# A change to a kernel

A Trainium2 kernel in raw Bass. Each change is traced through the code before it is run; then its result is given, and at the end why.

## The inputs

From the reference program:

~~~python
kernel_name = 'mk_hybrid_d1_jaxref_r4_37da21'
~~~

The reference program's inputs, by name, type and shape:

~~~text
L0_attn_a_x: float32 [2, 2048, 256]
L0_attn_a_Wqkv: float32 [256, 192]
L0_attn_a_Wout: float32 [64, 256]
L0_attn_a_bout: float32 [256]
L0_attn_b_Wq: float32 [256, 256]
L0_attn_b_bq: float32 [256]
L0_attn_b_Wk: float32 [256, 256]
L0_attn_b_bk: float32 [256]
L0_attn_b_Wv: float32 [256, 256]
L0_attn_b_bv: float32 [256]
L0_attn_b_Wo: float32 [256, 256]
L0_attn_b_bo: float32 [256]
L0_ffn_ln_gamma: float32 [256]
L0_ffn_ln_beta: float32 [256]
L0_ffn_abel_w: float32 [256, 256]
L0_ffn_abel_b: float32 [256]
L0_ffn_moe_gate_w: float32 [256, 8]
L0_ffn_moe_gate_b: float32 [8]
L0_ffn_ew1: float32 [8, 256, 512]
L0_ffn_eb1: float32 [8, 512]
L0_ffn_ew2: float32 [8, 512, 256]
L0_ffn_eb2: float32 [8, 256]
L0_ffn_gens: float32 [3, 256, 256]
L0_ffn_gc_w: float32 [512, 1]
L0_ffn_gc_b: float32 [1]
~~~

## The kernel

This version passes the check below. Parts that the changes do not touch are left out, as marked.

~~~python
from contextlib import ExitStack
import concourse.bass as bass
from concourse import mybir
F32, BF16, I32 = mybir.dt.float32, mybir.dt.bfloat16, mybir.dt.int32
ACT, ALU, AX = mybir.ActivationFunctionType, mybir.AluOpType, mybir.AxisListType
P = 128
EPS = 1e-5
BANK = 512
LOWEST = -3.0e38
def build(nc, d, out):
    B, N, C = d["L0_attn_a_x"].shape
    HD = d["L0_attn_a_Wout"].shape[0]
    E, _, H = d["L0_ffn_ew1"].shape
# ... lines 14 to 17 left out
    NT = T // P
    BT = N // P
    KC = C // P
    HC = H // P
    GT = BANK // P
    NG = NT // GT
    SLOTS = 2 * T // P + E - 1
    REGION = T + P
    CW = C + 2
    WORK = 7176
    ROUTE = 672
    QROW = 32
    ctx = ExitStack()
    with ctx:
        def sb(name, shape, dt=F32):
            return ctx.enter_context(nc.sbuf_tensor(name, shape, dt))
        taken = []
        def sem(name):
            taken.append(nc.alloc_semaphore(name))
            return taken[-1]
# ... lines 38 to 41 left out
        xs = sb("xs", [P, NT, C])
        xh = sb("xh", [P, NT, CW])
# ... lines 44 to 57 stand in the diff
        wvo = sb("wvo", [P, KC, C])
        qbias = sb("qbias", [P, KC])
        ident = sb("ident", [P, P])
        identb = sb("identb", [P, P], BF16)
        causal = sb("causal", [P, P], BF16)
        tri = sb("tri", [P, P], BF16)
        onesb = sb("onesb", [P, P], BF16)
        onesf = sb("onesf", [1, P])
# ... lines 66 to 72 left out
        ctxm = sb("ctxm", [HD + 1, B, C])
        wout = sb("wout", [HD, C])
        hmask = sb("hmask", [HD, HD])
        work = sb("work", [P, WORK])
        bank = ctx.enter_context(nc.psum_tensor("bank", [P, 8, BANK], F32))
        xg = nc.dram_tensor("slots_in", (E * REGION + P, CW), F32).ap()
        yg = nc.dram_tensor("results", (2 * T + 2 * P, CW), F32).ap()
        x_in = sem("x_in")
        class Arena:
            def __init__(self, flat):
                self.flat, self.at = flat, 0
            def take(self, *shape, dt=F32, rows=P):
                n = 1
                for s in shape:
                    n *= s
                w = n if dt in (F32, I32) else (n + 1) // 2
                v = self.flat[0:rows, self.at:self.at + w]
                self.at += w
                assert self.at <= self.flat.shape[1], self.at
                if dt != F32:
                    v = v.bitcast(dt)
                if len(shape) == 2:
                    v = v.rearrange("p (a b) -> p a b", a=shape[0])
                if len(shape) == 3:
                    v = v.rearrange("p (a b c) -> p a b c", a=shape[0], b=shape[1])
                return v
# ... lines 99 to 104 stand in the diff
            return bank[:, b:b + n, :].rearrange("p a b -> p (a b)")
        def copy(eng, o, i, scale=1.0):
# ... lines 107 to 132 stand in the diff
            gsum = a2.take(NROT * KC)
            gmx, gall = a2.take(1), a2.take(1)
            thr = a2.take(24)
            cmp = a2.take(24)
            sf, scf, scale = a2.take(1), a2.take(1), a2.take(1)
            sqi = a2.take(1, dt=I32)
            ki = a2.take(24, dt=I32)
            ei, bi = a2.take(E, dt=I32), a2.take(E, dt=I32)
            ti, ri, zi = a2.take(NT, dt=I32), a2.take(NT, dt=I32), a2.take(1, dt=I32)
            ji = a2.take(SLOTS, dt=I32)
            w_small, w_ew, w_gens, w_proj = sem("w_small"), sem("w_ew"), sem("w_gens"), sem("w_proj")
            zero_ok, zeroed = sem("zero_ok"), sem("blank_tile")
            consts, iotas, order = sem("consts"), sem("iotas"), sem("pool_order")
            bsel_ok, beta_mm, row_ok = sem("bsel_ok"), sem("beta_mm"), sem("row_ok")
            dve = sem("dve_order")
            g_mx, g_all, A_ok, AT_ps, AT_ok = sem("g_mx"), sem("g_all"), sem("A_ok"), sem("AT_ps"), sem("AT_ok")
# ... lines 149 to 155 stand in the diff
            with nc.Block() as block:
                @block.sync
                def _(sp):
                    one = lambda k: d[k].rearrange("(o n) -> o n", o=1)
                    colv = lambda k: d[k].rearrange("(c p) -> p c", p=P)
                    chunked = lambda k: d[k].rearrange("(c p) n -> p c n", p=P)
# ... lines 162 to 171 stand in the diff
                        sp.dma_start(o, i, allow_slow_non_contiguous=True).then_inc(w_small, 16)
                    for h in range(2):
# ... lines 174 to 179 stand in the diff
                    for c in range(HC):
                        sp.dma_start(ew2[:, c, :, :], d["L0_ffn_ew2"][:, c * P:(c + 1) * P, :].rearrange("e p h -> p e h")
                                     ).then_inc(w_ew, 16)
                    sp.wait_ge(zero_ok, 2)
                    sp.dma_start(xg[E * REGION:E * REGION + P, :], zero[:]).then_inc(zeroed, 16)
                    sp.wait_ge(zeroed, 16)
                @block.gpsimd
                def _(pool):
                    n = 0
                    def then(ins):
                        nonlocal n
                        n += 1
                        ins.then_inc(order, 1)
                        pool.wait_ge(order, n)
# ... lines 194 to 197 left out
                    select(ident[:], [[-1, P]], 0, 1, ALU.not_equal, 1.0).then_inc(consts, 1)
# ... lines 199 to 207 left out
                    select(causal[:], [[-1, P]], 0, 1, ALU.is_ge, LOWEST).then_inc(consts, 1)
# ... lines 209 to 216 left out
                    pool.memset(onesf[:], 1.0).then_inc(consts, 1)
# ... lines 218 to 230 left out
                def _(v):
                    n = 0
                    def then(ins):
                        nonlocal n
                        n += 1
                        ins.then_inc(dve, 1)
                        v.wait_ge(dve, n)
                    def parts(o, src, width, rows):
                        r, q = rem[0:rows, 0:width], p2[0:rows, 0:width]
                        then(v.tensor_copy(o[0:rows, :], src))
                        then(v.tensor_tensor(r, src, o[0:rows, :], ALU.subtract))
                        then(v.tensor_copy(q, r))
                        then(v.tensor_copy(o[QROW:QROW + rows, :], q))
                        then(v.tensor_tensor(r, r, q, ALU.subtract))
                        then(v.tensor_copy(o[2 * QROW:2 * QROW + rows, :], r))
# ... lines 246 to 259 left out
                    v.wait_ge(w_gens, 16)
# ... lines 261 to 271 left out
                    for m in range(NROT):
                        v.tensor_scalar(A[:, m], gens[:, m], scale, None, ALU.mult).then_inc(A_ok, 1)
                    v.wait_ge(A_ok, NROT)
                    v.wait_ge(consts, 2)
                    for m in range(NROT):
                        v.scalar_tensor_tensor(X[:, m], A[:, m], 1.0 / HORNER, eye, ALU.mult, ALU.add).then_inc(X_ok, 1)
                    for s, k in enumerate(range(HORNER - 1, 0, -1)):
                        for m in range(NROT):
                            v.wait_ge(horner_ps, NROT * s + m + 1)
                            v.scalar_tensor_tensor(X[:, m], bank[:, m, :].rearrange("p (c j) -> p c j", c=KC), 1.0 / k, eye,
                                                   ALU.mult, ALU.add).then_inc(X_ok, 1)
# ... lines 283 to 290 left out
                    v.wait_ge(rot_Y, 2)
                    v.tensor_copy(R, bank[:, 7, :].rearrange("p (c j) -> p c j", c=KC)).then_inc(rot_ok, 1)
# ... lines 293 to 316 stand in the diff
                    for o, k in zip(w4, "qkvo"):
                        act.dma_start(o, d[f"L0_attn_b_W{k}"].rearrange("(c p) n -> p c n", p=P)).then_inc(w_proj, 16)
                    for q in range(4):
                        ts = slice(q * NT // 4, (q + 1) * NT // 4)
# ... lines 321 to 323 left out
                    act.dma_start(wout[:], d["L0_attn_a_Wout"]).then_inc(x_in, 16)
                    for b in range(B):
                        act.dma_start(ctxm[HD:HD + 1, b, :], d["L0_attn_a_bout"].rearrange("(o n) -> o n", o=1)).then_inc(x_in, 16)
                    for m in range(NROT):
                        act.wait_ge(AT_ps, m + 1)
                        copy(act, AT[:, m], bank[:, m, :].rearrange("p (c j) -> p c j", c=KC)).then_inc(AT_ok, 1)
                    act.wait_ge(s_ok, 1)
                    s = act.value_load(sqi[0:1, 0:1], min_val=1, max_val=24)
                    with act.Fori(0, s) as i:
                        for m in range(NROT):
                            act.wait_ge(sq_T, i * NROT + (m + 1))
                            copy(act, AT[:, m], bank[:, m, :].rearrange("p (c j) -> p c j", c=KC)).then_inc(ET_ok, 1)
                    for q in range(2):
                        act.wait_ge(rot_T, q + 1)
                        copy(act, AT[:, 0], bank[:, 0, :].rearrange("p (c j) -> p c j", c=KC)).then_inc(rot_TS, 1)
                    act.wait_ge(at_ps, 1)
                    copy(act, wa[:], bank[:, 0, :].rearrange("p (c j) -> p c j", c=KC), C ** -0.5).then_inc(at_ok, 1)
                    act.wait_ge(at_ps, 2)
                    copy(act, woT, bank[:, 1, :].rearrange("p (c j) -> p c j", c=KC)).then_inc(at_ok, 1)
                    act.wait_ge(at_ps, 3)
# ... lines 344 to 354 stand in the diff
                        for kc in range(KC):
                            for ic in range(KC):
                                last = pe.transpose(bank[:, b, kc * C + ic * P:kc * C + (ic + 1) * P],
                                                    src[:, ic, kc * P:(kc + 1) * P], ident[:])
# ... lines 359 to 394 left out
                    pe.wait_ge(w_ew, 16 * (KC + HC))
                    pe.wait_ge(bsel_ok, 1)
                    for e in range(E):
                        for c in range(KC):
# ... lines 399 to 408 stand in the diff
                    product(0, wq, wk).then_inc(at_ps, 1)
                    transposed(1, wo, 0).then_inc(at_ps, 1)
# ... lines 411 to 414 left out
                    for j in range(KC):
                        for c in range(KC):
                            last = pe.matmul(bank[:, 6, j:j + 1], wk[:, c, j * P:(j + 1) * P], bqc[:, c:c + 1],
                                             start=(j == 0 and c == 0), stop=(c == KC - 1), skip_group_check=True)
# ... lines 419 to 421 left out
                    for c in range(KC):
                        last = pe.transpose(bank[:, 0, c * E:(c + 1) * E], eb2s[:, c * P:(c + 1) * P], ident[0:E, 0:E])
                    last.then_inc(eb2_T, 1)
                    pe.wait_ge(eb2_TS, 1)
# ... lines 426 to 449 stand in the diff
        class Norm:
            def __init__(self, name, arena):
                self.st = [arena.take(GT, 6) for _ in range(2)]
                self.sum = [arena.take(GT) for _ in range(2)]
                self.dif, self.m2, self.var = arena.take(GT), arena.take(GT), arena.take(GT)
                self.arg = [arena.take(2, GT) for _ in range(2)]
                self.root = [arena.take(2, GT) for _ in range(2)]
                self.stats_ok, self.sums_ok = sem(name + "_stats"), sem(name + "_sums")
                self.var_ok, self.arg_ok, self.root_ok = sem(name + "_var"), sem(name + "_arg"), sem(name + "_root")
            def statistics(self, v, n, tiles):
                u = n % 2
                st, dif, m2, var = self.st[u], self.dif, self.m2, self.var
                for t in range(GT):
                    v.bn_stats(st[:, t, :], tiles[:, t, :]).then_inc(self.stats_ok, 1)
# ... lines 464 to 466 left out
                v.tensor_tensor(m2, st[:, :, 2], st[:, :, 5], ALU.add).then_inc(self.sums_ok, 1)
                v.wait_ge(self.sums_ok, 3 * (n + 1))
                v.scalar_tensor_tensor(dif, dif, 0.25, dif, ALU.mult, ALU.mult).then_inc(self.var_ok, 1)
                v.wait_ge(self.var_ok, 2 * n + 1)
                v.scalar_tensor_tensor(var, m2, 1.0 / C, dif, ALU.mult, ALU.add).then_inc(self.var_ok, 1)
                v.wait_ge(self.var_ok, 2 * n + 2)
                v.tensor_scalar(self.arg[u][:, 0, :], var, EPS, None, ALU.add).then_inc(self.arg_ok, 1)
                v.tensor_scalar(self.arg[u][:, 1, :], var, 1.0 + EPS, EPS * EPS, ALU.mult, ALU.add).then_inc(self.arg_ok, 1)
# ... lines 475 to 488 left out
        def context():
            a = Arena(flat(ab))
            ln = [a.take(GT, C) for _ in range(2)]
            lnT = [a.take(KC, BANK) for _ in range(2)]
            vs = [a.take(GT, HD) for _ in range(2)]
# ... lines 494 to 496 left out
            cm = [a.take(HD, rows=HD) for _ in range(B)]
            nrm = Norm("a", a)
            nb_ok, ln_ok, lnT_ps, lnT_ok = sem("a_nb"), sem("a_ln"), sem("a_lnT_ps"), sem("a_lnT")
            kvq_ps, vq_ok, kmax_ok, ksh_ok = sem("a_kvq_ps"), sem("a_vq"), sem("a_kmax"), sem("a_kshift")
# ... lines 501 to 506 stand in the diff
                    pool.memset(work[HD:HD + 1, 0:T], 1.0).then_inc(ones_ok, 1)
                    pool.wait_ge(ones_ok, 1)
                    for g in range(NG):
                        nrm.roots(pool, g)
                @block.vector
                def _(v):
                    v.wait_ge(x_in, 16 * 8)
                    for g in range(NG + 1):
                        if g < NG:
# ... lines 516 to 522 left out
                            for t in range(GT):
                                v.tensor_scalar(ln[u][:, t, :], xs[:, g * GT + t, :], nrm.root[u][:, 0, t:t + 1],
                                                nb[u][:, t:t + 1], ALU.mult, ALU.add).then_inc(ln_ok, 1)
                        if g >= 1:
# ... lines 527 to 533 left out
                            after(v, ctx_ps, h - 1)
# ... lines 535 to 537 left out
                            v.tensor_reduce(ksum, ks[u], AX.X, ALU.add).then_inc(ksum_ok, 1)
                            v.wait_ge(ksum_ok, 2 * h + 1)
# ... lines 540 to 556 stand in the diff
                            after(act, ctx_ps, h - 1)
                            copy(act, qT[0:HD, h * BANK:(h + 1) * BANK], bank[0:HD, 5, :]).then_inc(vq_ok, 1)
# ... lines 559 to 579 stand in the diff
                            after(pe, ksh_ok, h)
                            after(pe, vq_ok, 2 * h)
                            for t in range(GT):
                                for c in range(KC):
                                    pe.matmul(bank[:, 4, t * 2 * HD:(t + 1) * 2 * HD], lnT[u][:, c, t * P:(t + 1) * P],
                                              wqkv[:, c, HD:3 * HD], start=(c == 0), stop=(c == KC - 1))
                            for c in range(KC):
# ... lines 587 to 605 stand in the diff
            nrm = Norm(f"f{r}", a)
            nb = [a.take(2, GT) for _ in range(2)]
# ... lines 608 to 619 stand in the diff
            cmpn, cmpt, weight = rt.take(E, NT), rt.take(SLOTS, E - 1), rt.take(SLOTS, E - 1)
            tf, row, used = rt.take(SLOTS), rt.take(SLOTS), rt.take(SLOTS)
# ... lines 622 to 625 left out
            x = Arena(flat(xh))
            xr = [x.take(CW) for _ in range(RING)]
            xrT = [x.take(KC, P) for _ in range(2)]
            hid = [x.take(H) for _ in range(2)]
            hidT = [x.take(HC, P) for _ in range(2)]
            yr = [x.take(CW) for _ in range(RING)]
            junk = x.take(C)
            back = [x.take(1, dt=I32) for _ in range(RING)]
            cb = Arena(flat(xh))
# ... lines 635 to 641 stand in the diff
            tails_ok, padded, texp_ok, scat = s("tails"), s("padded"), s("texp"), s("scattered")
            x_ld = [s(f"x_loaded{k}") for k in range(RING)]
# ... lines 644 to 647 left out
            z_ok, ez_ok, gate_ok, y2_ok, xab_ok, y1_ok, x2_ok, o_st = (
                s("z"), s("ez"), s("gate"), s("y2"), s("xab"), s("y1"), s("x2"), s("stored"))
# ... lines 650 to 655 stand in the diff
                    step(j, j % RING, j // RING)
                with eng.Fori(0, TURNS) as i:
# ... lines 658 to 665 left out
            with nc.Block() as block:
                @block.vector
                def _(v):
                    n = 0
                    def then(ins):
                        nonlocal n
                        n += 1
                        ins.then_inc(dve, 1)
                        v.wait_ge(dve, n)
# ... lines 675 to 682 left out
                    def normalise(g):
# ... lines 684 to 691 left out
                        for t in range(GT):
                            v.tensor_scalar(xh[:, g * GT + t, 0:C], xs[:, g * GT + t, :], nrm.root[u][:, 1, t:t + 1],
                                            nb[u][:, 1, t:t + 1], ALU.mult, ALU.add).then_inc(xh_ok, 1)
                    eb = eidx[:].unsqueeze(1).to_broadcast([P, GT, E])
                    def best(src, m, i, onehot):
                        then(v.tensor_reduce(m, src, AX.X, ALU.max))
                        then(v.tensor_tensor(eq, src, cols(m, E), ALU.is_ge))
                        then(v.tensor_tensor(cand, eq, eb, ALU.mult))
# ... lines 700 to 713 stand in the diff
                        then(v.tensor_reduce(csum, cnt[g % 2].rearrange("p t e -> p e t"), AX.X, ALU.add))
                        v.tensor_tensor(run[(g + 1) % 2], run[g % 2], csum, ALU.add).then_inc(run_ok, 1)
# ... lines 716 to 722 stand in the diff
                        then(v.tensor_reduce(posf, mine, AX.X, ALU.add))
                        v.tensor_copy(slot[:, :, tiles(g)], posf).then_inc(slot_ok, 1)
                    then(v.memset(run[0], 0.0))
                    statistics(0)
                    for g in range(NG + 2):
# ... lines 728 to 755 left out
                    v.tensor_copy(trow, row).then_inc(texp_ok, 1)
# ... lines 757 to 791 left out
                    v.wait_ge(gelu_ok, NG)
# ... lines 793 to 801 left out
                    def large(g, t, dense):
# ... lines 803 to 808 left out
                        else:
                            v.wait_ge(y2_ok, i + 1)
                            v.scalar_tensor_tensor(q[:, t, 0, 0:C], q[:, t, 0, 0:C], gw2[g % 2][:, t, 0:1], q[:, t, 1, 0:C],
                                                   ALU.mult, ALU.add).then_inc(y1_ok, 1)
                    for g in range(NG + 1):
                        u = g % 2
                        if g < NG:
# ... lines 816 to 836 left out
                            v.tensor_tensor(gw2[u], wts[:, tiles(g), :], cols(gate[u], 2), ALU.mult).then_inc(gate_ok, 1)
                            v.tensor_tensor(shut[u], z[u], gate[u], ALU.mult).then_inc(gate_ok, 1)
# ... lines 839 to 850 left out
                def _(pool):
                    nrm.roots(pool, 0)
                    for g in range(NG + 2):
                        if g + 1 < NG:
                            nrm.roots(pool, g + 1)
                        if g >= 2:
                            pool.wait_ge(rows_ok, 2 * (g - 1))
                            pool.wait_ge(slot_ok, g - 1)
                            for t in range((g - 2) * GT, (g - 1) * GT):
                                for k in range(2):
                                    pool.indirect_dma_start(out=xg, out_offset=bass.IndirectOffsetOnAxis(ap=slot[:, k, t:t + 1], axis=0),
                                                            in_=xh[:, t, :], in_offset=None).then_inc(scat, 16)
# ... lines 863 to 869 left out
                def _(sp):
                    sp.wait_ge(tails_ok, 1)
                    for e in range(E):
                        at = sp.value_load(tails[0:1, e:e + 1], min_val=e * REGION, max_val=e * REGION + T)
                        sp.dma_start(xg[bass.ds(at, P), :], zero[:]).then_inc(padded, 16)
                    sp.wait_ge(texp_ok, 2)
                    sp.wait_ge(padded, 16 * E)
                    sp.wait_ge(scat, 16 * 2 * NT)
                    def fetch(j, k):
                        at = sp.value_load(trow[0:1, j:j + 1] if isinstance(j, int) else trow[0:1, bass.ds(j, 1)],
                                           min_val=0, max_val=E * REGION)
                        sp.dma_start(xr[k % RING], xg[bass.ds(at, P), :]).then_inc(x_ld[k % RING], 16)
                    def step(j, k, turn):
                        if not isinstance(j, int) or j + RING < SLOTS:
                            sp.wait_ge(back_ok, j + 1)
# ... lines 885 to 888 left out
                    sp.wait_ge(y_st, 16 * SLOTS)
                    y = yg[0:2 * T, :].rearrange("(t p k) c -> p t (k c)", p=P, k=2)
                    for g in range(NG):
                        after(sp, x2_ok, g - RING + 1)
                        sp.dma_start(res[g % RING].rearrange("p t k c -> p t (k c)"), y[:, tiles(g), :]).then_inc(y_ld[g % RING], 16)
                    if r == 1:
                        o = out.rearrange("b (n p) c -> p (b n) c", p=P)
                        for g in range(NG):
                            sp.wait_ge(x2_ok, g + 1)
                            sp.dma_start(o[:, tiles(g), :], xs[:, tiles(g), :]).then_inc(o_st, 16)
                        sp.wait_ge(o_st, 16 * NG)
                @block.scalar
                def _(act):
                    for g in range(NG + 1):
                        if g < NG:
                            act.wait_ge(xT_ps, g + 1)
                            after(act, ab_ps, g - 1)
                            copy(act, xT[g % 2].rearrange("p c n -> p (c n)"), psum(2, 2)).then_inc(xT_ok, 1)
                            act.wait_ge(xh_ok, GT * (g + 1))
                            for t in range(GT):
                                act.activation(xs[:, g * GT + t, :], xs[:, g * GT + t, :], ACT.Identity, scale=c1[g % 2][:, t:t + 1],
# ... lines 910 to 916 stand in the diff
                    def copy_y(j, k, turn):
                        act.wait_ge(dn_ps, j + 1)
                        after(act, y_st, 16 * (j - RING + 1))
                        copy(act, yr[k % RING][:, 0:C], bank[:, 6 + k % 2, 0:C]).then_inc(y_ok, 1)
                    def step(j, k, turn):
                        act.wait_ge(up_ps, j + 1)
                        after(act, hidT_ps, j - 1)
                        act.activation(hid[k % 2], bank[:, 2 + k % 2, :], ACT.Gelu).then_inc(hid_ok, 1)
# ... lines 925 to 939 left out
                def _(pe):
                    def attend(g):
                        after(pe, x1_ok, 2 * g)
                        for t in range(GT):
                            last = pe.matmul(bank[:, t // 2, (t % 2) * C:(t % 2 + 1) * C],
# ... lines 945 to 971 stand in the diff
                        for t in range(GT - 1):
                            m = GT - 1 - t
                            last = pe.matmul(o[:, t + 1:, :], onesb[:], cnt[g % 2][:, t:t + 1, :].to_broadcast([P, m, E]),
                                             start=False, stop=(t == GT - 2), skip_group_check=True)
# ... lines 976 to 979 left out
                    for g in range(NG + 2):
                        if g >= 2:
                            rank(g - 2)
                        if g < NG:
                            pe.wait_ge(xh_ok, GT * (g + 1))
                            after(pe, xT_ok, g)
                            for c in range(KC):
                                for t in range(GT):
                                    last = pe.transpose(bank[:, 2 + c, t * P:(t + 1) * P], xh[:, g * GT + t, c * P:(c + 1) * P],
# ... lines 989 to 1000 stand in the diff
                        return pe.value_load(texp[0:1, j:j + 1] if isinstance(j, int) else texp[0:1, bass.ds(j, 1)],
                                             min_val=0, max_val=E - 1)
                    def turn_x(j, k, turn):
                        pe.wait_ge(x_ld[k % RING], turn * 16 + 16)
                        after(pe, xrT_ok, j - 1)
                        for c in range(KC):
                            last = pe.transpose(bank[:, k % 2, c * P:(c + 1) * P], xr[k % RING][:, c * P:(c + 1) * P], ident[:])
# ... lines 1008 to 1040 left out
        def attention():
            a = Arena(flat(xh))
            lnT, qpT = a.take(KC, N), a.take(KC, N)
            a2 = Arena(flat(ab))
# ... lines 1045 to 1047 left out
            ln = [w.take(GT, C) for _ in range(2)]
# ... lines 1049 to 1052 left out
            nb_ok, ln_ok, lnT_ps, lnT_ok = sem("b_nb"), sem("b_ln"), sem("b_lnT_ps"), sem("b_lnT")
            qv_ps, q_ok, v_ok = sem("b_qv_ps"), sem("b_q"), sem("b_v")
            sc_ps, max_ok, exp_ok = sem("b_sc_ps"), sem("b_max"), sem("b_exp")
            pT_ps, pT_ok, pv_ok, inv_ok, x3_ok = sem("b_pT_ps"), sem("b_pT"), sem("b_pv"), sem("b_inv"), sem("b_x3")
            GB = NG // B
# ... lines 1058 to 1063 left out
            with nc.Block() as block:
# ... lines 1065 to 1069 left out
                def _(v):
                    for b in range(B):
                        for g in range(b * GB, (b + 1) * GB):
# ... lines 1073 to 1075 left out
                            v.scalar_tensor_tensor(nb[u], nrm.sum[u], -0.5, nrm.root[u][:, 0, :], ALU.mult, ALU.mult).then_inc(nb_ok, 1)
                            v.wait_ge(nb_ok, g + 1)
                            after(v, lnT_ps, g - 1)
                            for t in range(GT):
                                v.tensor_scalar(ln[u][:, t, :], xs[:, g * GT + t, :], nrm.root[u][:, 0, t:t + 1],
                                                nb[u][:, t:t + 1], ALU.mult, ALU.add).then_inc(ln_ok, 1)
                        for i in range(BT + 1):
                            n = b * BT + i
                            if i < BT:
                                v.wait_ge(sc_ps, n + 1)
                                v.tensor_reduce(nmax[:, i:i + 1], psum(0, 4)[:, 0:(i + 1) * P], AX.X, ALU.max, negate=True).then_inc(max_ok, 1)
                            if i >= 1:
# ... lines 1088 to 1091 left out
                                v.scalar_tensor_tensor(xs[:, n - 1, :], bank[:, 6 + (n - 1) % 2, 0:C], rinv[:, i - 1:i], xs[:, n - 1, :],
                                                       ALU.mult, ALU.add).then_inc(x3_ok, 1)
                @block.scalar
                def _(act):
                    for b in range(B):
                        after(act, pv_ok, weighed(b * BT))
                        for g in range(b * GB, (b + 1) * GB + 1):
                            l = g - b * GB
                            if l < GB:
                                act.wait_ge(lnT_ps, g + 1)
                                copy(act, lnT[:, :, l * BANK:(l + 1) * BANK], bank[:, 0:2, :]).then_inc(lnT_ok, 1)
                            if l >= 1:
# ... lines 1104 to 1107 left out
                                copy(act, val[:, (l - 1) * GT:l * GT, :].rearrange("p t c -> p (t c)"), psum(4, 2)).then_inc(v_ok, 1)
                        for i in range(BT + 1):
                            n = b * BT + i
                            if i >= 1:
                                for c in range((i - 1) // GT + 1):
# ... lines 1113 to 1116 left out
                                    copy(act, pT[k % 2][:, 0:wd], bank[:, 4 + k % 2, 0:wd]).then_inc(pT_ok, 1)
# ... lines 1118 to 1123 left out
                def _(pe):
                    def scores(b, i):
                        n = b * BT + i
                        if i == 0:
                            pe.wait_ge(q_ok, KC * GB * (b + 1))
                            pe.wait_ge(v_ok, GB * (b + 1))
# ... lines 1130 to 1161 left out
                    for b in range(B):
                        for g in range(b * GB, (b + 1) * GB + 1):
# ... lines 1164 to 1174 left out
                            if l >= 1:
                                h, m = g - 1, l - 1
                                pe.wait_ge(lnT_ok, h + 1)
# ... lines 1178 to 1222 left out
~~~

## The check

Each version is built for the chip and then run in the instruction-level simulator with its race detector on. The run must end, and the outputs must be finite and agree with the reference within bounds. A version can fail by a data race, a semaphore race, a deadlock, NaN or inf, wrong values, a read of memory that it has not written, or a refusal by the build. The simulator fills memory that was never written with NaN and refuses most reads of bytes that still belong to an earlier tile. The race detector takes semaphore waits and drains, with what follows from them, as order. Queue order serves between TensorE's matmuls and transposes, except in the row-tile case below; on another engine it does not order a compute instruction's write after an earlier compute instruction's read, whatever the distance. It also counts as data races, when nothing orders them, two engines on one PSUM bank and 32-partition quadrant, reads included; two matmuls from different row tiles of one tiling mode into one bank and quadrant; and two Pool instructions in which different Q7 cores both read or both write the same 16 partitions, the cores being counted from each operand's start partition. A wait on an engine's compute instruction covers its earlier compute instructions. Most reads of SBUF or PSUM bytes last written under another tensor's name are refused, padding included.

## Change 1, to the kernel above

~~~diff
--- before.py
+++ after.py
@@ -44,14 +44,12 @@
         ab = sb("ab", [P, NT, C])
         ew1 = sb("ew1", [P, KC, E, H])
         ew2 = sb("ew2", [P, HC, E, C])
-        abw = sb("abw", [P, KC, C])
-        gw = sb("gw", [P, KC, E])
+        abw = sb("abw", [P, KC, C + E])
         gcw = sb("gcw", [P, 2, C])
         gcb = sb("gcb", [P, 1])
-        gateb = sb("gateb", [1, E])
         eb1p = sb("eb1p", [2 * QROW + E, H], BF16)
         eb2p = sb("eb2p", [2 * QROW + E, C], BF16)
-        abbp = sb("abbp", [2 * QROW + 1, C], BF16)
+        abbp = sb("abbp", [2 * QROW + 1, C + E], BF16)
         vbp = sb("vbp", [2 * QROW + 1, C], BF16)
         sel = sb("sel", [2 * QROW + E, E, P], BF16)
         wa = sb("wa", [P, KC, C])
@@ -99,6 +97,7 @@
         def flat(t):
             return t[:].rearrange("p a b -> p (a b)")
         wqkv = flat(ab)[:, NT * C - KC * 3 * HD:].rearrange("p (c n) -> p c n", c=KC)
+        R = flat(xh)[:, 0:KC * C].rearrange("p (c j) -> p c j", c=KC)
         def cols(view, bc):
             return view.unsqueeze(len(view.shape)).to_broadcast(list(view.shape) + [bc])
         def psum(b, n=1):
@@ -107,26 +106,25 @@
             return eng.activation(o, i, ACT.Copy, scale=scale)
         def weights():
             a = Arena(flat(xh))
+            a.take(KC, C)
             gens = a.take(NROT, KC, C)
             A = a.take(NROT, KC, C)
             AT = a.take(NROT, KC, C)
             X = a.take(NROT, KC, C)
             eye = a.take(KC, C)
-            R = a.take(KC, C)
             w = work[:]
             a2 = Arena(w)
             a3 = Arena(flat(ab)[:, NT * C // 2:])
             w4 = [a3.take(KC, C) for _ in range(4)]
             woT = a2.take(KC, C)
-            ew2T = [a2.take(KC, H) for _ in range(2)]
             bsel = a2.take(KC, E * E)
             gam, bet = a2.take(KC), a2.take(KC)
             bqc, bvc = a2.take(KC), a2.take(KC)
             eb2s = a2.take(C, rows=E)
             eb2T = a2.take(KC, E)
             eb1s = a2.take(H, rows=E)
-            row = a.take(3, C, rows=1)
-            grow = a2.take(E, rows=1)
+            row = a2.take(2, C, rows=1)
+            frow = a2.take(C + E, rows=1)
             rem = a2.take(H, rows=E)
             rem2 = a2.take(C, rows=E)
             p2 = a2.take(H, rows=E, dt=BF16)
@@ -149,7 +147,6 @@
             horner_ps, X_ok, s_ok = sem("horner_ps"), sem("X_ok"), sem("s_ok")
             sq_T, ET_ok, sq_Y = sem("sq_T"), sem("ET_ok"), sem("sq_Y")
             rot_T, rot_TS, rot_Y, rot_ok = sem("rot_T"), sem("rot_TS"), sem("rot_Y"), sem("rot_ok")
-            fold_T, fold_TS, fold_Y, fold_ok = sem("fold_T"), sem("fold_TS"), sem("fold_Y"), sem("fold_ok")
             eb2_T, eb2_TS, eb2_Y = sem("eb2_T"), sem("eb2_TS"), sem("eb2_Y")
             at_ps, at_ok, vb_ok = sem("at_ps"), sem("at_ok"), sem("vb_ok")
             HORNER = 10
@@ -162,10 +159,10 @@
                     small = [
                         (gam, colv("L0_ffn_ln_gamma")), (bet, colv("L0_ffn_ln_beta")),
                         (bqc, colv("L0_attn_b_bq")), (bvc, colv("L0_attn_b_bv")),
-                        (abw[:], chunked("L0_ffn_abel_w")), (gw[:], chunked("L0_ffn_moe_gate_w")),
+                        (abw[:, :, 0:C], chunked("L0_ffn_abel_w")), (abw[:, :, C:], chunked("L0_ffn_moe_gate_w")),
                         (eb1s, d["L0_ffn_eb1"]), (eb2s, d["L0_ffn_eb2"]),
-                        (row[:, 0, :], one("L0_ffn_abel_b")), (row[:, 1, :], one("L0_attn_b_bo")),
-                        (grow, one("L0_ffn_moe_gate_b")),
+                        (frow[:, 0:C], one("L0_ffn_abel_b")), (row[:, 0, :], one("L0_attn_b_bo")),
+                        (frow[:, C:], one("L0_ffn_moe_gate_b")),
                     ]
                     assert len(small) == 11
                     for o, i in small:
@@ -174,6 +171,7 @@
                         sp.dma_start(gcw[:, h, :], d["L0_ffn_gc_w"][(1 - h) * C:(2 - h) * C, :].rearrange("n o -> (o n)")
                                      .partition_broadcast(P)).then_inc(w_small, 16)
                     sp.dma_start(gcb[:], d["L0_ffn_gc_b"].partition_broadcast(P)).then_inc(w_small, 16)
+                    sp.wait_ge(w_gens, 16)
                     for c in range(KC):
                         sp.dma_start(ew1[:, c, :, :], d["L0_ffn_ew1"][:, c * P:(c + 1) * P, :].rearrange("e p h -> p e h")
                                      ).then_inc(w_ew, 16)
@@ -293,24 +291,19 @@
                     v.wait_ge(consts, 12)
                     v.wait_ge(beta_mm, 1)
                     then(v.tensor_tensor(eb1s, eb1s, bank[0:E, 3, :], ALU.add))
-                    then(v.tensor_tensor(row[:, 0, :], row[:, 0, :], bank[0:1, 4, 0:C], ALU.add))
-                    then(v.tensor_tensor(gateb[:], grow, bank[0:1, 4, C:C + E], ALU.add))
+                    then(v.tensor_tensor(frow, frow, bank[0:1, 4, 0:C + E], ALU.add))
                     parts(eb1p, eb1s, H, E)
-                    parts(abbp, row[:, 0, :], C, 1)
+                    parts(abbp, frow, C + E, 1)
                     for c in range(KC):
                         v.tensor_scalar(ew1[:, c], ew1[:, c], gam[:, c:c + 1], None, ALU.mult)
                         v.tensor_scalar(abw[:, c], abw[:, c], gam[:, c:c + 1], None, ALU.mult)
-                        v.tensor_scalar(gw[:, c], gw[:, c], gam[:, c:c + 1], None, ALU.mult)
                     v.wait_ge(at_ps, 4)
-                    then(v.tensor_tensor(row[:, 2, :], row[:, 1, :], bank[0:1, 5, 0:C], ALU.add))
-                    parts(vbp, row[:, 2, :], C, 1)
+                    then(v.tensor_tensor(row[:, 1, :], row[:, 0, :], bank[0:1, 5, 0:C], ALU.add))
+                    parts(vbp, row[:, 1, :], C, 1)
                     v.tensor_scalar(qbias[:], bank[:, 6, 0:KC], C ** -0.5, None, ALU.mult).then_inc(vb_ok, 1)
                     v.wait_ge(eb2_Y, 1)
                     then(v.tensor_copy(rem2[0:E, :], bank[0:E, 2, 0:C]))
                     parts(eb2p, rem2[0:E, :], C, E)
-                    for e in range(E):
-                        v.wait_ge(fold_Y, e + 1)
-                        v.tensor_copy(ew2[:, :, e, :], psum(6, 2).rearrange("p (h c) -> p h c", h=HC)).then_inc(fold_ok, 1)
                 @block.scalar
                 def _(act):
                     act.dma_start(gens, d["L0_ffn_gens"].rearrange("m (c p) j -> p m c j", p=P)).then_inc(w_gens, 16)
@@ -344,11 +337,6 @@
                     copy(act, wvo[:], bank[:, 2, :].rearrange("p (c j) -> p c j", c=KC)).then_inc(at_ok, 1)
                     act.wait_ge(eb2_T, 1)
                     copy(act, eb2T, bank[:, 0, 0:KC * E].rearrange("p (c e) -> p c e", c=KC)).then_inc(eb2_TS, 1)
-                    for e in range(E):
-                        act.wait_ge(fold_T, e + 1)
-                        if e >= 2:
-                            act.wait_ge(fold_Y, e - 1)
-                        copy(act, ew2T[e % 2], psum(4, 2).rearrange("p (c h) -> p c h", c=KC)).then_inc(fold_TS, 1)
                 @block.tensor
                 def _(pe):
                     def transposed(b, src, m):
@@ -399,10 +387,7 @@
                             pe.matmul(bank[0:E, 3, :], bsel[:, c, e * E:(e + 1) * E], ew1[:, c, e, :],
                                       start=(e == 0 and c == 0), stop=(e == E - 1 and c == KC - 1))
                     for c in range(KC):
-                        pe.matmul(bank[0:1, 4, 0:C], bet[:, c:c + 1], abw[:, c, :], start=(c == 0), stop=(c == KC - 1))
-                    for c in range(KC):
-                        last = pe.matmul(bank[0:1, 4, C:C + E], bet[:, c:c + 1], gw[:, c, :],
-                                         start=False, stop=(c == KC - 1), skip_group_check=True)
+                        last = pe.matmul(bank[0:1, 4, 0:C + E], bet[:, c:c + 1], abw[:, c, :], start=(c == 0), stop=(c == KC - 1))
                     last.then_inc(beta_mm, 1)
                     pe.wait_ge(w_proj, 16 * 4)
                     wq, wk, wv, wo = w4
@@ -426,24 +411,6 @@
                     for c in range(KC):
                         last = pe.matmul(bank[0:E, 2, 0:C], eb2T[:, c, :], R[:, c, :], start=(c == 0), stop=(c == KC - 1))
                     last.then_inc(eb2_Y, 1)
-                    pe.wait_ge(vb_ok, 1)
-                    for e in range(E + 1):
-                        if e < E:
-                            pe.wait_ge(fold_TS, e)
-                            for c in range(KC):
-                                for h in range(HC):
-                                    last = pe.transpose(bank[:, 4 + c, h * P:(h + 1) * P], ew2[:, h, e, c * P:(c + 1) * P], ident[:])
-                            last.then_inc(fold_T, 1)
-                        if e >= 1:
-                            pe.wait_ge(fold_TS, e)
-                            if e >= 2:
-                                pe.wait_ge(fold_ok, e - 1)
-                            y = psum(6, 2).rearrange("p (h c) -> p h c", h=HC)
-                            for h in range(HC):
-                                for c in range(KC):
-                                    last = pe.matmul(y[:, h, :], ew2T[(e - 1) % 2][:, c, h * P:(h + 1) * P], R[:, c, :],
-                                                     start=(c == 0), stop=(c == KC - 1))
-                            last.then_inc(fold_Y, 1)
         def after(eng, semaphore, value):
             if not isinstance(value, int) or value >= 1:
                 eng.wait_ge(semaphore, value)
@@ -501,6 +468,13 @@
             kexp_ok, ksum_ok, k_ok, ctx_ps = sem("a_kexp"), sem("a_ksum"), sem("a_k"), sem("a_ctx_ps")
             cm_ok, m_ps, ones_ok, m_ok = sem("a_cm"), sem("a_m_ps"), sem("a_ones"), sem("a_m")
             GB = NG // B
+            fa = Arena(flat(xh)[:, KC * C:])
+            HH = HC // 2
+            ew2T = [fa.take(KC, HH * P) for _ in range(2)]
+            fold_T, fold_TS, fold_Y, fold_ok = sem("fold_T"), sem("fold_TS"), sem("fold_Y"), sem("fold_ok")
+            half = lambda n: (n // 2, slice(n % 2 * HH, (n % 2 + 1) * HH))
+            FY = (3, 7)
+            assert 2 * E == 2 * NG
             with nc.Block() as block:
                 @block.gpsimd
                 def _(pool):
@@ -540,17 +514,28 @@
                             v.reciprocal(ksum, ksum).then_inc(ksum_ok, 1)
                             v.wait_ge(ksum_ok, 2 * h + 2)
                             v.tensor_tensor(ks[u], ks[u], cols(ksum, DH), ALU.mult).then_inc(k_ok, 1)
+                    v.wait_ge(ctx_ps, NG)
                     for b in range(B):
-                        v.wait_ge(ctx_ps, GB * (b + 1))
-                        v.tensor_tensor(cm[b], bank[0:HD, 6 + b, 0:HD], hmask[:], ALU.mult).then_inc(cm_ok, 1)
+                        v.tensor_tensor(cm[b], bank[0:HD, 6, b * HD:(b + 1) * HD], hmask[:], ALU.mult).then_inc(cm_ok, 1)
                 @block.scalar
                 def _(act):
+                    def turn(n):
+                        act.wait_ge(fold_T, n + 1)
+                        after(act, fold_Y, n - 1)
+                        copy(act, ew2T[n % 2].rearrange("p c h -> p (c h)"), bank[:, 2, :]).then_inc(fold_TS, 1)
+                    def folded(n):
+                        e, hs = half(n)
+                        act.wait_ge(fold_Y, n + 1)
+                        copy(act, ew2[:, hs, e, :], bank[:, FY[n % 2], :].rearrange("p (h c) -> p h c", h=HH)).then_inc(fold_ok, 1)
                     for g in range(NG + 1):
                         if g < NG:
                             u = g % 2
                             act.wait_ge(lnT_ps, g + 1)
                             after(act, kvq_ps, g - 1)
-                            copy(act, lnT[u].rearrange("p c n -> p (c n)"), psum(2 * u, 2)).then_inc(lnT_ok, 1)
+                            copy(act, lnT[u].rearrange("p c n -> p (c n)"), psum(0, 2)).then_inc(lnT_ok, 1)
+                            turn(2 * g)
+                        if g >= 1:
+                            folded(2 * g - 1)
                         if g >= 1:
                             h, u = g - 1, (g - 1) % 2
                             act.wait_ge(kvq_ps, h + 1)
@@ -559,21 +544,41 @@
                             act.wait_ge(ksh_ok, h + 1)
                             copy(act, vs[u], bank[:, 4, :].rearrange("p (t x) -> p t x", t=GT)[:, :, HD:2 * HD]).then_inc(vq_ok, 1)
                             act.activation(ks[u], ks[u], ACT.Exp).then_inc(kexp_ok, 1)
+                        if g < NG:
+                            folded(2 * g)
+                            turn(2 * g + 1)
                     for b in range(B):
                         act.wait_ge(m_ps, b + 1)
-                        copy(act, ctxm[0:HD, b, :], bank[0:HD, 2 * b, 0:C], HD ** -0.5).then_inc(m_ok, 1)
+                        copy(act, ctxm[0:HD, b, :], bank[0:HD, b, 0:C], HD ** -0.5).then_inc(m_ok, 1)
                 @block.tensor
                 def _(pe):
+                    def turn(n):
+                        e, hs = half(n)
+                        after(pe, fold_TS, n)
+                        for c in range(KC):
+                            for h in range(HH):
+                                last = pe.transpose(bank[:, 2, (c * HH + h) * P:(c * HH + h + 1) * P],
+                                                    ew2[:, hs.start + h, e, c * P:(c + 1) * P], ident[:])
+                        last.then_inc(fold_T, 1)
+                    def fold(n):
+                        pe.wait_ge(fold_TS, n + 1)
+                        after(pe, fold_ok, n - 1)
+                        for h in range(HH):
+                            for c in range(KC):
+                                last = pe.matmul(bank[:, FY[n % 2], h * C:(h + 1) * C], ew2T[n % 2][:, c, h * P:(h + 1) * P],
+                                                 R[:, c, :], start=(c == 0), stop=(c == KC - 1))
+                        last.then_inc(fold_Y, 1)
                     for g in range(NG + 2):
                         if g < NG:
                             u = g % 2
                             pe.wait_ge(ln_ok, GT * (g + 1))
-                            after(pe, lnT_ok, g - 1)
+                            after(pe, lnT_ok, g)
                             for c in range(KC):
                                 for t in range(GT):
-                                    last = pe.transpose(bank[:, 2 * u + c, t * P:(t + 1) * P], ln[u][:, t, c * P:(c + 1) * P],
+                                    last = pe.transpose(bank[:, c, t * P:(t + 1) * P], ln[u][:, t, c * P:(c + 1) * P],
                                                         ident[:])
                             last.then_inc(lnT_ps, 1)
+                            turn(2 * g)
                         if 1 <= g <= NG:
                             h, u = g - 1, (g - 1) % 2
                             pe.wait_ge(lnT_ok, h + 1)
@@ -587,19 +592,24 @@
                                 last = pe.matmul(bank[0:HD, 5, :], wqkv[:, c, 0:HD], lnT[u][:, c, :],
                                                  start=(c == 0), stop=(c == KC - 1))
                             last.then_inc(kvq_ps, 1)
+                        if g < NG:
+                            fold(2 * g)
+                            turn(2 * g + 1)
                         if g >= 2:
                             h, u = g - 2, (g - 2) % 2
                             b = h // GB
                             pe.wait_ge(k_ok, h + 1)
                             pe.wait_ge(vq_ok, 2 * (h + 1))
                             for t in range(GT):
-                                last = pe.matmul(bank[0:HD, 6 + b, 0:HD], vs[u][:, t, :],
+                                last = pe.matmul(bank[0:HD, 6, b * HD:(b + 1) * HD], vs[u][:, t, :],
                                                  ks[u].rearrange("p (t h) e -> p t (h e)", t=GT)[:, t, :],
-                                                 start=(h % GB == 0 and t == 0), stop=(h % GB == GB - 1 and t == GT - 1))
+                                                 start=(h % GB == 0 and t == 0), stop=(h % GB == GB - 1 and t == GT - 1), skip_group_check=True)
                             last.then_inc(ctx_ps, 1)
+                        if g < NG:
+                            fold(2 * g + 1)
                     for b in range(B):
                         pe.wait_ge(cm_ok, b + 1)
-                        pe.matmul(bank[0:HD, 2 * b, 0:C], cm[b], wout[:], start=True, stop=True).then_inc(m_ps, 1)
+                        pe.matmul(bank[0:HD, b, 0:C], cm[b], wout[:], start=True, stop=True).then_inc(m_ps, 1)
         def mixture(r):
             a = Arena(work[:, T:WORK - ROUTE])
             xT = [a.take(KC, BANK) for _ in range(2)]
@@ -608,12 +618,13 @@
             c1 = [a.take(GT) for _ in range(2)]
             m1, m2, i1, i2 = (a.take(GT) for _ in range(4))
             posf = a.take(2, GT)
-            mine, l2 = a.take(2, GT, E), a.take(GT, E)
+            mine = a.take(2, GT, E)
             eq, cand = mine[:, 0], mine[:, 1]
             cnt = [a.take(GT, E, dt=BF16) for _ in range(2)]
             csum = a.take(E)
             run = [a.take(E, dt=BF16) for _ in range(2)]
             pos = a.take(GT, E)
+            lg = [a.take(GT, E) for _ in range(2)]
             rt = Arena(work[:, 0:T])
             ones, total = rt.take(NT), rt.take(E)
             ntile, tincl, ends = rt.take(E), rt.take(E), rt.take(E)
@@ -635,7 +646,7 @@
             res = [cb.take(GT, 2 * CW).rearrange("p t (k c) -> p t k c", k=2) for _ in range(RING)]
             s = lambda name: sem(f"m{r}_" + name)
             att_ps, x1_ok, nb_ok, xh_ok, res_ok = s("att_ps"), s("x1"), s("nb"), s("xh"), s("res")
-            xT_ps, xT_ok, lg_ps, ab_ps, gelu_ok = s("xT_ps"), s("xT"), s("logits_ps"), s("dense_ps"), s("gelu")
+            xT_ps, xT_ok, ab_ps, gelu_ok, lg_ok = s("xT_ps"), s("xT"), s("dense_ps"), s("gelu"), s("logits")
             dve, cnt_ok, rank_ps, pos_ok, slot_ok, rows_ok = (s("order"), s("cnt"), s("rank_ps"), s("pos"), s("slot"), s("rows"))
             run_ok, d_ok, ed_ok, tot_ps = s("run"), s("d"), s("ed"), s("tot_ps")
             zab_ok = s("zab")
@@ -650,6 +661,7 @@
             FIRST = 2 * RING - 1
             TURNS = (SLOTS - 1 - FIRST) // RING
             TAIL = FIRST + TURNS * RING
+            ranks = bank[:, 4, C + E:C + E + GT * E].rearrange("p (t e) -> p t e", t=GT)
             tiles = lambda g: slice(g * GT, (g + 1) * GT)
             def over_tiles(eng, step, each=None):
                 for j in range(FIRST):
@@ -700,14 +712,14 @@
                         then(v.tensor_reduce(i, cand, AX.X, ALU.min))
                         then(v.tensor_tensor(onehot, eb, cols(i, E), ALU.is_equal))
                     def choose(g):
-                        logits = bank[:, 6, 0:GT * E].rearrange("p (t e) -> p t e", t=GT)
+                        logits = lg[g % 2]
                         oh1, oh2 = oh[:, 0, tiles(g), :], oh[:, 1, tiles(g), :]
-                        v.wait_ge(lg_ps, g + 1)
+                        v.wait_ge(lg_ok, g + 1)
                         best(logits, m1, i1, oh1)
                         v.tensor_copy(xh[:, tiles(g), C], token[:, tiles(g)]).then_inc(rows_ok, 1)
                         v.tensor_scalar(xh[:, tiles(g), C + 1], i1, float(E), None, ALU.add).then_inc(rows_ok, 1)
-                        then(v.scalar_tensor_tensor(l2, oh1, LOWEST, logits, ALU.mult, ALU.add))
-                        best(l2, m2, i2, oh2)
+                        then(v.scalar_tensor_tensor(logits, oh1, LOWEST, logits, ALU.mult, ALU.add))
+                        best(logits, m2, i2, oh2)
                         v.tensor_tensor(cnt[g % 2], oh1, oh2, ALU.add).then_inc(cnt_ok, 1)
                         v.tensor_tensor(dtop[:, tiles(g)], m2, m1, ALU.subtract).then_inc(d_ok, 1)
                         v.wait_ge(cnt_ok, g + 1)
@@ -716,7 +728,7 @@
                         v.wait_ge(run_ok, g + 1)
                     def locate(g):
                         v.wait_ge(rank_ps, g + 1)
-                        v.tensor_tensor(pos, bank[:, 7, 0:GT * E].rearrange("p (t e) -> p t e", t=GT),
+                        v.tensor_tensor(pos, ranks,
                                         ebase[:].unsqueeze(1).to_broadcast([P, GT, E]), ALU.add).then_inc(pos_ok, 1)
                         v.wait_ge(pos_ok, g + 1)
                         then(v.tensor_tensor(mine, oh[:, :, tiles(g), :], pos.unsqueeze(1).to_broadcast([P, 2, GT, E]), ALU.mult))
@@ -910,7 +922,9 @@
                                                bias=nb[g % 2][:, 0, t:t + 1]).then_inc(res_ok, 1)
                         if g >= 1:
                             act.wait_ge(ab_ps, g)
-                            act.activation(ab[:, tiles(g - 1), :].rearrange("p t c -> p (t c)"), psum(4, 2), ACT.Gelu
+                            after(act, cnt_ok, g - 2)
+                            copy(act, lg[(g - 1) % 2], bank[:, 4:4 + GT, C:C + E]).then_inc(lg_ok, 1)
+                            act.activation(ab[:, tiles(g - 1), :], bank[:, 4:4 + GT, 0:C], ACT.Gelu
                                            ).then_inc(gelu_ok, 1)
                     act.wait_ge(d_ok, NG)
                     act.activation(dtop, dtop, ACT.Exp).then_inc(ed_ok, 1)
@@ -945,27 +959,20 @@
                                              qT[:, (g * GT + t) * P:(g * GT + t + 1) * P], ctxm[:, g * B // NG, :],
                                              start=True, stop=True)
                         last.then_inc(att_ps, 1)
-                    def logits(g):
+                    def dense(g):
                         pe.wait_ge(xT_ok, g + 1)
-                        after(pe, cnt_ok, g)
+                        after(pe, gelu_ok, g)
+                        after(pe, pos_ok, g - 1)
                         for t in range(GT):
-                            o = bank[:, 6, t * E:(t + 1) * E]
-                            for c in range(KC):
-                                pe.matmul(o, xT[g % 2][:, c, t * P:(t + 1) * P], gw[:, c, :], start=(c == 0), stop=False)
-                            last = pe.matmul(o, onesf[:], gateb[:], start=False, stop=True)
-                        last.then_inc(lg_ps, 1)
-                    def dense(g):
-                        after(pe, gelu_ok, g)
-                        for t in range(GT):
-                            o = bank[:, 4 + t // 2, (t % 2) * C:(t % 2 + 1) * C]
+                            o = bank[:, 4 + t, 0:C + E]
                             for c in range(KC):
                                 pe.matmul(o, xT[g % 2][:, c, t * P:(t + 1) * P], abw[:, c, :], start=(c == 0), stop=False)
                             last = pe.matmul(o, onesb[0:2 * QROW + 1, :], abbp[:], start=False, stop=True)
                         last.then_inc(ab_ps, 1)
                     def rank(g):
                         pe.wait_ge(cnt_ok, g + 1)
-                        after(pe, pos_ok, g)
-                        o = bank[:, 7, 0:GT * E].rearrange("p (t e) -> p t e", t=GT)
+                        pe.wait_ge(gelu_ok, g + 1)
+                        o = ranks
                         pe.matmul(o, tri[:], cnt[g % 2], start=True, stop=False, skip_group_check=True)
                         pe.matmul(o, onesb[:], run[g % 2].unsqueeze(1).to_broadcast([P, GT, E]), start=False, stop=False,
                                   skip_group_check=True)
@@ -989,12 +996,11 @@
                                                         ident[:])
                             last.then_inc(xT_ps, 1)
                         if 1 <= g <= NG:
-                            logits(g - 1)
-                        if 1 <= g <= NG:
                             dense(g - 1)
                         if r == 0 and g + 2 < NG:
                             attend(g + 2)
                     pe.wait_ge(run_ok, NG)
+                    pe.wait_ge(gelu_ok, NG)
                     pe.matmul(bank[:, 6, 0:E], onesb[:], run[NG % 2], start=True, stop=True).then_inc(tot_ps, 1)
                     pe.wait_ge(texp_ok, 1)
                     def expert(j):
~~~

### Trace

1. The diff, in order.
- Buffers: `abw` becomes [P, KC, C+E] and absorbs `gw`; `gateb` goes; `abbp` widens to C+E.
- Weights: `R` becomes the first KC*C words of `xh`; `frow` holds the joined bias; DMA targets follow; SP waits `w_gens` before the ew1/ew2 loads; the beta matmul becomes one group in bank 4; the fold of `ew2` leaves this phase.
- Context: fold in halves, with transposes in bank 2 and products in banks 3 and 7; lnT uses banks 0 and 1 only; both ctx groups share bank 6; m results go to banks 0 and 1.
- Mixture: `l2` becomes a two-slot `lg`; `lg_ps` becomes `lg_ok`; dense writes banks 4 to 7 with logits at columns C:C+E; ranks move to bank 4; waits in `dense` and `rank` change; a `gelu_ok` wait precedes the totals in bank 6.

2. Sizes. `bank[:, 2 + k % 2, :]` as one hidden row suggests H = 512, and `psum(2, 2)` as KC*BANK words gives KC = 2, C = 256, HC = 4. HD = 64 fits the 2*HD*GT columns of bank 4. The new assertion gives E = NG; with B = 2 and T = 4096, E = NG = 8 fits the work arena. A dense row takes 264 columns and ranks occupy columns 264 to 295 of bank 4, all under 512.

3. Does the mixture arena still fit? Its limit is 7176 - 672 - 4096 = 2408 words. xT takes 2048; Norm 48 + 8 + 12 + 16 + 16 = 100; nb 16; c1 8; m1..i2 16; posf 8; mine 64; cnt 32; csum 8; run 8; pos 32; lg 64. The sum is 2404 words, 9616 of 9632 bytes. It fits by 16 bytes.

4. Weights phase. `a.take(KC, C)` reserves exactly the words of `R`, so the arena total is unchanged. The three parts of `abbp` at rows 0, 32 and 64 receive C+E columns from `frow`, and `rem` and `p2` have H = 512 columns. `frow` is loaded by two DMAs counted in `w_small`, still 11 entries. The new SP wait for `w_gens` >= 16 is met by the ACT DMA at the head of its queue. Nothing circular appears.

5. Context, fold handshakes. Trip 0 on PE: lnT(0), turn(0), fold(0) waiting fold_TS >= 1, turn(1) waiting fold_TS >= 1, fold(1) waiting fold_TS >= 2. ACT: lnT copy, turn(0), folded(0) waiting fold_Y >= 1, turn(1). These advance alternately. Trip 3: PE turn(6) waits fold_TS >= 6, which ACT reached through turn(5) at the end of trip 2; fold(6) waits fold_TS >= 7 and fold_ok >= 5, and ACT folded(5) precedes folded(6). At g = 8 ACT folded(15) waits fold_Y >= 16, given by PE at trip 7. Banks 3 and 7 are reused only after the copy two halves back. `ew2T` slot n%2 is rewritten after fold_Y >= n-1, past fold(n-2). No cycle.

6. Is an open group broken in bank 6? Group b = 0 occupies columns 0:64 and closes at h = 3; b = 1 starts at h = 4. The Trainium skill's PSUM page says a first matmul clears bits over the bank, not data, so the finished sums survive. DVE reads only after ctx_ps >= NG. Writing m to banks 0 and 1 follows the last lnT_ok wait. `R` and `ew2T` sit in xh words 0:512 and from 512 on, so they do not overlap.

7. Is `lg` safe? ACT copies group g-1 after `cnt_ok` >= g-2, so choose(g-3), the previous user of the slot, has finished reading. choose(g) waits `lg_ok` >= g+1. The in-place LOWEST update is separated by `then`. Closed.

8. Bank 4 now has three users: PE dense and rank writes, ACT reads for `lg` and gelu, and the DVE read of `ranks` in `locate`. PE trip i runs rank(i-2), then transposes while i < NG, then dense(i-1). Before writing, rank(i-2) waits gelu_ok >= i-1, so ACT has finished with dense(i-2). That side closes.

9. Is the DVE read of rank(i-2) finished before dense(i-1) writes bank 4? `locate(g)` reads after rank_ps >= g+1 and then raises pos_ok to g+1, so pos_ok >= i-1 is required. `dense(g)` has `after(pe, pos_ok, g - 1)`, which with g = i-1 demands pos_ok >= i-2. At i = 2, dense(1) asks for pos_ok >= 0, no wait at all, although rank(0) has just been written. At i = 5, dense(4) asks 3 where four ranks exist. At i = 8, dense(7) asks 6 where seven exist.

10. Might another wait supply the order? For i < NG the transposes wait `xh_ok` >= GT*(i+1); that could cover locate(i-2) if DVE calls it before normalise(i), but the DVE loop body is left out. At i = NG = 8 there are no transposes. dense(7) waits xT_ok >= 8, gelu_ok >= 7 and pos_ok >= 6. gelu_ok >= 7 was already required before rank(6), and xT_ok = 8 comes earlier on ACT than that gelu(6). locate(6) cannot start before rank(6) completes, so no wait already met by then includes it. pos_ok >= 6 covers only locate(5).

11. Thus dense(7) may write columns 0:264 of bank 4, on all quadrants, while DVE reads columns 264:296. The disjoint columns do not help: the Trainium skill's PSUM page says a TensorE write and a VectorE read in one bank and quadrant collide whatever the columns. The later gelu read by ACT in bank 4 is exposed to the same late `locate` read.

12. Other waits: tot_ps in bank 6 follows gelu_ok >= NG, so ACT is done with it. The build, the semaphore graph and arena space show no earlier stop. The forecast is a data race in the first mixture: a bank 4 conflict between PE `dense` and DVE `locate`, one count short and without any ordering at the last dense group.

Verdict before the run: it fails with a data race (chance of passing: 6 in 100).

### Result

The version failed with a data race.

~~~text
PsumBankConflict: PSUM bank conflict (core 0): PE WRITE(bank) and the earlier DVE READ(bank) both use PSUM bank 4, partitions 0-31, and nothing orders them: the earlier instruction is DVE instruction #364 and engine PE is only synchronized with DVE instructions through #363.
Prior Instruction I-1732 : DVE TensorTensor wait:S[m0_rank_ps]>=1 out=[dt.float32@work_set+6404:[[7176, 128], [1, 32]]] in=[dt.float32@bank_set+2312:[[4096, 128], [1, 32]], dt.float32@ebase_set:[[8, 128], [0, 4], [1, 8]]] op=AluOpType.add  update:S[m0_pos]++1
Current Instruction I-4081 :  PE Matmult wait:S[m0_gelu]>=1 out=[dt.float32@bank_set+2048:[[4096, 128], [1, 264]]] in=[dt.float32@abw_set:[[528, 128], [1, 264]], dt.float32@work_set+5120:[[7176, 128], [1, 128]]] start_tensor_calc=True stop_tensor_calc=False tile_size=(128, 128) tile_position=(0, 0) 
~~~

## Trying a fix

Step 9 names the fault: the PE write behind `S[m0_gelu]>=1` is `dense(1)`, and DVE #364, behind `S[m0_rank_ps]>=1`, is `locate(0)`'s read of `ranks` in bank 4. PE is ordered only through #363. `dense(g)` must wait for `pos_ok` >= g.

~~~diff
--- before.py
+++ after.py
@@ -963,5 +963,5 @@
                         pe.wait_ge(xT_ok, g + 1)
                         after(pe, gelu_ok, g)
-                        after(pe, pos_ok, g - 1)
+                        after(pe, pos_ok, g)
                         for t in range(GT):
                             o = bank[:, 4 + t, 0:C + E]
~~~

With `pos_ok` >= g, `locate(g - 1)` has read bank 4 before `dense(g)` writes it; `ab_ps` carries that order to ACT, and the next `rank(g)` inherits it. The risk is a deadlock if `choose(g)` preceded `locate(g - 1)` on DVE. #363 and #364 are adjacent, and `choose(1)` cannot finish before `dense(1)`, so `locate(0)` comes first; later trips likely match. A hidden fault in values remains possible. Chance of passing: 88 in 100.

The patched version passed the check.

The pass confirms the ordering in both mixtures and bears out the try's guess about the later trips of the left-out DVE loop, as no deadlock came; the patched version was not run on a chip. It cures the fault, keeping the whole change. Given up is the overlap of `dense(g)` with the read of `ranks` that opens `locate(g - 1)`; the rest of `locate` may still overlap it: the wait stands before the loop over `t`, so the matmuls into banks 5 to 7 wait too, though `ranks` lies only in bank 4.

## Why change 1 failed

The deciding rule is in the Trainium skill's PSUM page and in the check: two engines on one bank and quadrant with nothing to order them can collide, even at disjoint columns. Before the change, ranks stood in bank 7, apart from dense in banks 4 and 5, and `rank` itself waited `after(pe, pos_ok, g)`. A chip would be harmed whenever the accesses overlap: error 1004 and wrong read data (not run here).

The trace in hindsight. Step 9 decided it, and step 11 gave the bank rule; both hold. One sentence of step 4 is false, with no effect on the verdict: taking `R`'s words with `a.take(KC, C)` is neutral by itself, but the total of arena `a` is not unchanged, because the diff also moves `row` from `a` to `a2` and so frees its 3*C words in `a`. Recounts agree: work_set+6404 equals 4096 + 2308, which confirms the arena order of step 3 up to `pos` and T = 4096; `pos` (32) and `lg` (64) then bring the total to 2404 of 2408 words. Step 10 left open whether `xh_ok` covers the early groups, resting on the left-out DVE loop; the message settles that at dense(1) it does not. The argument for dense(7) is sound but was not reached, as the check stopped earlier. The second exposure in step 11, ACT reading bank 4 beside a late `locate`, is absent from the patched version: the `pos_ok` wait precedes `ab_ps`, on which ACT waits.

To carry over. When a change brings accesses of different engines into one PSUM bank and quadrant, recount the waits that order each access against the latest earlier one by another engine, on every trip, the first and last included, even where the columns are disjoint.
